# Attention scores moved from fp32 matmuls to stacked fp16 high and low parts, with the key mask added by a separate one-row bf16 matmul

A Trainium2 kernel in raw Bass, reviewed for correctness before it was run.

## The reference

~~~python
import numpy as np
import jax
import jax.numpy as jnp
def _softmax(x, axis=-1):
    return jax.nn.softmax(x, axis=axis)
def _gelu(x):
    return jax.nn.gelu(x, approximate=True)
def _silu(x):
    return jax.nn.silu(x)
def _sigmoid(x):
    return jax.nn.sigmoid(x)
def _layernorm(x, axis=-1, eps=1e-05):
    m = jnp.mean(x, axis=axis, keepdims=True)
    v = jnp.var(x, axis=axis, keepdims=True)
    return (x - m) / jnp.sqrt(v + eps)
def _scatter_add(tgt, idx, src, axis=0):
    return tgt.at[idx].add(src)
def _segment_sum(src, seg, n):
    return jax.ops.segment_sum(src, seg, n)
kernel_name = 'mk_cond_resid_d2_seqx_r2_dbef81'
def setup_inputs(seed: int=0):
    np.random.seed(seed)
    _w = jnp.asarray
    def _rec_inputs():
        import jax
        import jax.numpy as jnp
        _rk = jax.random.key(seed)
        x = 7.22e-05 + 1 * jax.random.normal(jax.random.fold_in(_rk, 1), (8, 512, 1024), jnp.float32)
        _lenS = 512 - jax.random.randint(jax.random.fold_in(_rk, 7), (8,), 0, max(1, 512 // 4) + 1, jnp.int32)
        _lenS2 = 512 - jax.random.randint(jax.random.fold_in(_rk, 8), (8,), 0, max(1, 512 // 4) + 1, jnp.int32)
        cond_2048 = jax.random.bernoulli(jax.random.fold_in(_rk, 11), 0.8975, (8, 1024)).astype(jnp.float32)
        return (x, cond_2048)
    x, cond_2048 = _rec_inputs()
    def _L0_cond_setup():
        import math
        import jax, jax.numpy as jnp
        import numpy as np
        ENCODER_SIZE = 512
        NUM_HEADER = 16
        DK = ENCODER_SIZE // NUM_HEADER
        B, S = (4, 1024)
        key = jax.random.key(seed)
        kx, km, kq, kk, kv, ko = jax.random.split(key, 6)
        x = jax.random.normal(kx, (B, ENCODER_SIZE, S), dtype=jnp.float32)
        mask = (jax.random.uniform(km, (B, S)) < 0.9).astype(jnp.float32)
        lim = math.sqrt(6.0 / (ENCODER_SIZE + DK))
        Wq = jax.random.uniform(kq, (NUM_HEADER, ENCODER_SIZE, DK), minval=-lim, maxval=lim, dtype=jnp.float32)
        Wk = jax.random.uniform(kk, (NUM_HEADER, ENCODER_SIZE, DK), minval=-lim, maxval=lim, dtype=jnp.float32)
        Wv = jax.random.uniform(kv, (NUM_HEADER, ENCODER_SIZE, DK), minval=-lim, maxval=lim, dtype=jnp.float32)
        limo = math.sqrt(6.0 / ENCODER_SIZE)
        Wo = jax.random.uniform(ko, (ENCODER_SIZE, ENCODER_SIZE), minval=-limo, maxval=limo, dtype=jnp.float32)
        return {'x': x, 'mask': mask, 'Wq': Wq, 'Wk': Wk, 'Wv': Wv, 'Wo': Wo}
    _L0_cond_all = _L0_cond_setup()
    _L0_cond_in = {k: v for k, v in _L0_cond_all.items() if k in ('Wq', 'Wk', 'Wv', 'Wo')}
    del _L0_cond_all
    def _L1_cond_setup():
        import jax, jax.numpy as jnp
        import numpy as np
        DT = 0.01
        EPSILON = 0.08
        ALPHA = 0.7
        BETA = 0.8
        CLAMP = 20.0
        B, T, N = (128, 128, 1024)
        def _derivative(q, p, drive, coupling, bias):
            i_couple = jnp.tanh(q) @ coupling.T
            dq = q - q ** 3 / 3.0 - p + drive + i_couple + bias
            dp = EPSILON * (q + ALPHA - BETA * p)
            return (dq, dp)
        def _rk4_step(q, p, drive, coupling, bias):
            dq1, dp1 = _derivative(q, p, drive, coupling, bias)
            dq2, dp2 = _derivative(q + 0.5 * DT * dq1, p + 0.5 * DT * dp1, drive, coupling, bias)
            dq3, dp3 = _derivative(q + 0.5 * DT * dq2, p + 0.5 * DT * dp2, drive, coupling, bias)
            dq4, dp4 = _derivative(q + DT * dq3, p + DT * dp3, drive, coupling, bias)
            q_next = q + DT / 6.0 * (dq1 + 2 * dq2 + 2 * dq3 + dq4)
            p_next = p + DT / 6.0 * (dp1 + 2 * dp2 + 2 * dp3 + dp4)
            q_next = jnp.clip(q_next, -CLAMP, CLAMP)
            p_next = jnp.clip(p_next, -CLAMP, CLAMP)
            return (q_next, p_next)
        key = jax.random.key(seed)
        k1, k2, k3, k4 = jax.random.split(key, 4)
        return {'q0': jax.random.normal(k1, (B, N), dtype=jnp.float32), 'p0': jax.random.normal(k2, (B, N), dtype=jnp.float32), 'input_drive_seq': jax.random.normal(k3, (B, T, N), dtype=jnp.float32), 'coupling': jax.random.normal(k4, (N, N), dtype=jnp.float32) * 0.01, 'bias': jnp.zeros((N,), dtype=jnp.float32)}
    _L1_cond_all = _L1_cond_setup()
    _L1_cond_in = {k: v for k, v in _L1_cond_all.items() if k in ('coupling', 'bias')}
    del _L1_cond_all
    return {'x': x, 'cond_2048': cond_2048, 'L0_cond_Wq': _L0_cond_in['Wq'], 'L0_cond_Wk': _L0_cond_in['Wk'], 'L0_cond_Wv': _L0_cond_in['Wv'], 'L0_cond_Wo': _L0_cond_in['Wo'], 'L1_cond_coupling': _L1_cond_in['coupling'], 'L1_cond_bias': _L1_cond_in['bias']}
def reference(x, cond_2048, L0_cond_Wq, L0_cond_Wk, L0_cond_Wv, L0_cond_Wo, L1_cond_coupling, L1_cond_bias):
    import jax
    import jax.numpy as jnp
    def _L0_cond_ref(x, mask, Wq, Wk, Wv, Wo):
        import math
        import jax, jax.numpy as jnp
        import numpy as np
        ENCODER_SIZE = 512
        NUM_HEADER = 16
        DK = ENCODER_SIZE // NUM_HEADER
        B, S = (4, 1024)
        num_header = Wq.shape[0]
        dk = Wq.shape[2]
        sqrt_dk_inv = 1.0 / math.sqrt(dk)
        xt = jnp.transpose(x, (0, 2, 1))
        q = xt @ Wq[1]
        k = xt @ Wk[1]
        v = xt @ Wv[1]
        scores = jnp.einsum('bqd,bkd->bqk', q, k) * sqrt_dk_inv
        hmask = mask[:, None, :]
        vmask = mask[:, :, None]
        scores = scores * hmask + (1.0 - hmask) * -1e+30
        attn = jax.nn.softmax(scores, axis=2) * vmask
        head = attn @ v
        heads = jnp.tile(head, (1, 1, num_header))
        out = heads @ Wo
        return jnp.transpose(out, (0, 2, 1))
    def _L1_cond_ref(q0, p0, input_drive_seq, coupling, bias):
        import jax, jax.numpy as jnp
        import numpy as np
        DT = 0.01
        EPSILON = 0.08
        ALPHA = 0.7
        BETA = 0.8
        CLAMP = 20.0
        B, T, N = (128, 128, 1024)
        def _derivative(q, p, drive, coupling, bias):
            i_couple = jnp.tanh(q) @ coupling.T
            dq = q - q ** 3 / 3.0 - p + drive + i_couple + bias
            dp = EPSILON * (q + ALPHA - BETA * p)
            return (dq, dp)
        def _rk4_step(q, p, drive, coupling, bias):
            dq1, dp1 = _derivative(q, p, drive, coupling, bias)
            dq2, dp2 = _derivative(q + 0.5 * DT * dq1, p + 0.5 * DT * dp1, drive, coupling, bias)
            dq3, dp3 = _derivative(q + 0.5 * DT * dq2, p + 0.5 * DT * dp2, drive, coupling, bias)
            dq4, dp4 = _derivative(q + DT * dq3, p + DT * dp3, drive, coupling, bias)
            q_next = q + DT / 6.0 * (dq1 + 2 * dq2 + 2 * dq3 + dq4)
            p_next = p + DT / 6.0 * (dp1 + 2 * dp2 + 2 * dp3 + dp4)
            q_next = jnp.clip(q_next, -CLAMP, CLAMP)
            p_next = jnp.clip(p_next, -CLAMP, CLAMP)
            return (q_next, p_next)
        drive_tbn = jnp.swapaxes(input_drive_seq, 0, 1)
        def scan_fn(carry, drive):
            q, p = carry
            q, p = _rk4_step(q, p, drive, coupling, bias)
            return ((q, p), q)
        (_, _), q_trace_tbn = jax.lax.scan(scan_fn, (q0, p0), drive_tbn)
        return jnp.swapaxes(q_trace_tbn, 0, 1)
    x = x + _L0_cond_ref(x, cond_2048, L0_cond_Wq, L0_cond_Wk, L0_cond_Wv, L0_cond_Wo)
    x = x + _L1_cond_ref(cond_2048, cond_2048, x, L1_cond_coupling, L1_cond_bias)
    return x
_drawn_inputs = setup_inputs
def setup_inputs(seed=0):
    import zlib
    import numpy as np
    out = dict(_drawn_inputs(seed))
    spreads = {'L1_cond_bias': (0.0, 0.1)}
    factors = {}
    for name, (base, spread) in spreads.items():
        noise = np.random.default_rng([zlib.crc32(name.encode()), seed]).standard_normal(out[name].shape)
        drawn = base * np.exp(spread * noise) if base else spread * noise
        out[name] = jnp.asarray(drawn.astype(out[name].dtype))
    for name, factor in factors.items():
        out[name] = (out[name] * factor).astype(out[name].dtype)
    return out
~~~

## The kernel before

This version passed the check below.

Parts that the change does not touch are left out, as marked.

~~~python
import concourse.bass as bass
from concourse import mybir
from contextlib import ExitStack
import struct
F32 = mybir.dt.float32
F16 = mybir.dt.float16
I32 = mybir.dt.int32
ALU = mybir.AluOpType
ACT = mybir.ActivationFunctionType
AX = mybir.AxisListType
P = 128
B = 8
T = 512
N = 1024
NC = N // P
KT = T // P
DK = 32
VROW = 2 * DK
COLS = NC * B
BANK = 512
NBANK = 8
HALVES = N // BANK
TILES = BANK // P
MASKED = -1e30
DT, EPS, ALPHA, BETA, CLAMP = 0.01, 0.08, 0.7, 0.8, 20.0
SHIFT = ALPHA / BETA
STAGES = 4
STEPS = T
RISE = DT / 2 * EPS
STEP = [DT / 2, DT / 2, DT, DT / 6]
THIRD = 5592405 / 2 ** 24
# ... lines 32 to 34 left out
P_SUM = [(k == 0) + 2 * G1[k] + 2 * G2[k] + G3[k] for k in range(3)]
Q_SUM = [-DT * RISE * G2[0], 1 - DT * RISE * G2[1], 2 - DT * RISE * G2[2]]
def single(x):
    return struct.unpack("f", struct.pack("f", x))[0]
CURVE = single(-STEP[3] / 3)
OFFSET = single((STEP[3] + THIRD) / CURVE)
Q_STEP = [single(THIRD * Q_SUM[1]), single(Q_SUM[2] / Q_SUM[1])]
Q_KEPT = 1 - THIRD - Q_STEP[0] - Q_STEP[0] * Q_STEP[1] - (CURVE * OFFSET - STEP[3] - THIRD)
P_ALL = 1 + P_SUM[1] + P_SUM[2]
Y_PART = single(1 + DT * RISE * G1[1])
CHUNKS = [(0, 3), (3, 8)]
NCH = len(CHUNKS)
ORDER = [(0, 0), (0, 1), (1, 0), (1, 1)]
PARTS = 2
FIRST, REST = range(PARTS)
SQ = 32
STRIPS = P // SQ
ROWS = PARTS * B
PE_STAGES = 2
UNROLLED = 2
TANH_EXP = 12
TANH_SCALE = 2.0 ** TANH_EXP
COUP_EXP = 14
UNIT_EXP = TANH_EXP + COUP_EXP
FORECASTS = [1.0, 1.5, 2.0]
DRIVE_LOADS = 8
MATRICES = 4
FILLED = MATRICES + 8
STORE_STEPS = 32
def build(nc, x, x_pt, cond, cond_p, wq, wk, wv, wo, coupling_t, bias_p, out_pt):
    ctx = ExitStack()
    with ctx:
        def sb(name, shape, dt=F32):
            return ctx.enter_context(nc.sbuf_tensor(name, shape, dt))
        def sem(name):
            return ctx.enter_context(nc.semaphore(name))
        drive = sb("drive", [P, T + 3, COLS])
        steps = drive[:, 1:1 + T, :]
        drive_cols = drive[:, :, :].rearrange("p t c -> p (t c)")
        coup = sb("coup", [P, NC, PARTS, STRIPS, NC, SQ], F16)
        tanh_parts = sb("tanh_parts", [P, 2, NC, ROWS], F16)
        xb = sb("xb", [P, KT, N])
        w_qkv = sb("w_qkv", [P, KT, 3 * DK])
        q_aug = sb("q_aug", [P, N])
        k_aug = sb("k_aug", [P, N])
        head_t = sb("head_t", [P, BANK])
        wo_sum = sb("wo_sum", [P, T])
        mask_v = sb("mask_v", [P, N])
        mask_bc = mask_v[0:DK + 1, :]
        v_t = mask_v[VROW:VROW + DK, :]
        v_sb = sb("v_sb", [P, NC, DK])
        stack_sum = v_sb[:, 0:STRIPS, :]
        probs = sb("probs", [P, 2, N])
        probs_t = sb("probs_t", [P, NC, BANK])
        neg_max = sb("neg_max", [P, NC])
        row_sum = sb("row_sum", [P, NC])
        inv_sum = sb("inv_sum", [P, NC])
        row_scale = sb("row_scale", [P, NC])
        ident = sb("ident", [P, P])
        stack = sb("stack", [P, P // DK, DK])
        ones_row = sb("ones_row", [1, P])
        col_max = sb("col_max", [P, NC])
        all_max = sb("all_max", [P, 1])
        top = sb("top", [1, 1])
        power = sb("power", [P, 1])
        inv_power = sb("inv_power", [P, 1])
        coup_scale = sb("coup_scale", [P, 1])
        cond_sb = sb("cond_sb", [P, NC, B])
        bias_sb = sb("bias_sb", [P, NC])
        xb_cols = xb[:, :, :].rearrange("p c n -> p (c n)")
        turned_sums = xb_cols[:, 0:NC * SQ].rearrange("p (c r) -> p c r", r=SQ)
# ... lines 106 to 141 left out
        ps = ctx.enter_context(nc.psum_tensor("ps", [P, NBANK, BANK], F32))
        score_ps = [ps[:, 0:2, :].rearrange("p a n -> p (a n)"), ps[:, 2:4, :].rearrange("p a n -> p (a n)")]
        turn_ps = [ps[:, 4, :], ps[:, 5, :]]
        head_ps = ps[:, 6, :]
        out_ps = [ps[:, 7, :], ps[:, 6, :]]
        qkv_ps = score_ps[0]
        small_ps = ps[:, 7, :]
        coup_loaded = [sem(f"coup_loaded{c}") for c in range(NC)]
        consts_loaded = sem("consts_loaded")
        wo_loaded = sem("wo_loaded")
        drive_loaded = sem("drive_loaded")
        x_loaded = sem("x_loaded")
        mask_loaded = sem("mask_loaded")
        stored = sem("stored")
        pool_ready = sem("pool_ready")
        stack_ready = sem("stack_ready")
        wo_summed = sem("wo_summed")
        wo_ready = sem("wo_ready")
        maxes_ready = sem("maxes_ready")
        max_turned = sem("max_turned")
        top_ready = sem("top_ready")
        max_spread = sem("max_spread")
        scale_ready = sem("scale_ready")
        unit_ready = sem("unit_ready")
        coup_high = sem("coup_high")
        coup_low = sem("coup_low")
        setup = sem("setup")
        qkv_done = sem("qkv_done")
        q_ready = sem("q_ready")
        k_ready = sem("k_ready")
        v_copied = sem("v_copied")
        mask_row_ready = sem("mask_row_ready")
        v_turned = sem("v_turned")
        v_ready = sem("v_ready")
        scores_done = sem("scores_done")
        max_ready = sem("max_ready")
        probs_ready = sem("probs_ready")
        turned = [sem("turned0"), sem("turned1")]
        turned_copied = [sem("turned_copied0"), sem("turned_copied1")]
        head_done = sem("head_done")
        head_ready = sem("head_ready")
        inv_ready = sem("inv_ready")
        row_scale_ready = sem("row_scale_ready")
        out_done = sem("out_done")
        out_added = sem("out_added")
        product_done = [sem(f"product_done{j}") for j in range(NCH)]
        product_turned = [sem(f"product_turned{j}") for j in range(NCH)]
        q_next = [sem(f"q_next{j}") for j in range(NCH)]
        tanh_ready = [sem(f"tanh_ready{j}") for j in range(NCH)]
        parts_ready = [sem(f"parts_ready{j}") for j in range(NCH)]
        start_ready = sem("start_ready")
        start_done = sem("start_done")
# ... lines 194 to 228 left out
        def _(sp):
            for i, w in enumerate((wq, wk, wv)):
                sp.dma_start(w_qkv[:, :, DK * i:DK * (i + 1)],
                             w.rearrange("(c p) d -> p c d", p=P)).then_inc(consts_loaded, 16)
            sp.dma_start(cond_sb[:, :, :], cond_p).then_inc(consts_loaded, 16)
            sp.dma_start(bias_sb[:, :], bias_p).then_inc(consts_loaded, 16)
            def load(b):
                wait_if_any(sp, qkv_done, b)
                sp.dma_start(xb[:, :, :], x[bass.ds(b, 1), :, :].rearrange("o (c p) n -> p (o c) n", p=P))\
                  .then_inc(x_loaded, 16)
                wait_if_any(sp, k_ready, b)
                wait_if_any(sp, mask_row_ready, b)
                sp.dma_start(mask_bc[:, :], cond[bass.ds(b, 1), :].broadcast_to([DK + 1, N]))\
                  .then_inc(mask_loaded, 16)
            load(0)
            for c in range(NC):
                sp.dma_start(coup_stage(c), coupling_t[P * c:P * (c + 1), :]).then_inc(coup_loaded[c], 16)
            for i in range(DRIVE_LOADS):
                if i == DRIVE_LOADS - DRIVE_LOADS // 4:
                    sp.wait_ge(coup_high, NC)
                    sp.wait_ge(coup_low, NC)
                s = slice(i * T // DRIVE_LOADS, (i + 1) * T // DRIVE_LOADS)
                sp.dma_start(steps[:, s, :], x_pt[:, s, :]).then_inc(drive_loaded, 16)
            with sp.Fori(1, B) as b:
                load(b)
            with sp.Fori(0, T // STORE_STEPS) as i:
                sp.wait_ge(traced, i * STORE_STEPS + (1 + STORE_STEPS))
                sp.dma_start(out_pt[:, bass.ds(i * STORE_STEPS, STORE_STEPS), :],
                             steps[:, bass.ds(i * STORE_STEPS, STORE_STEPS), :]).then_inc(stored, 16)
            sp.wait_ge(stored, 16 * (T // STORE_STEPS))
        @block.gpsimd
        def _(pool):
            nc.gpsimd.memset(ident[:, :], 0.0).then_inc(pool_ready, 1)
            pool.wait_ge(pool_ready, 1)
            nc.gpsimd.memset(stack[:, :, :], 0.0).then_inc(pool_ready, 1)
            pool.wait_ge(pool_ready, 2)
            nc.gpsimd.affine_select(out=ident[:, :], in_=ident[:, :], compare_op=ALU.not_equal, fill=1.0,
                                    base=0, pattern=[[-1, P]], channel_multiplier=1).then_inc(pool_ready, 1)
            pool.wait_ge(pool_ready, 3)
            nc.gpsimd.affine_select(out=stack[:, :, :], in_=stack[:, :, :], compare_op=ALU.not_equal,
                                    fill=1.0, base=0, pattern=[[-DK, P // DK], [-1, DK]],
                                    channel_multiplier=1).then_inc(pool_ready, 1)
            fills = [(wo_sum[:, :], 0.0), (ones_row[:, :], 1.0), (head_t[:, :], 0.0),
                     (q_aug[:, :], 0.0), (k_aug[:, :], 0.0), (q_aug[DK:DK + 1, :], 1.0),
                     (drive[:, 0, :], 0.0), (drive[:, 1 + T:3 + T, :], 0.0)]
            for i, (buffer, value) in enumerate(fills):
                pool.wait_ge(pool_ready, 4 + i)
                nc.gpsimd.memset(buffer, value).then_inc(pool_ready, 1)
        @block.scalar
        def _(act):
            act.dma_start(probs[:, :, :].rearrange("p a (c n) -> p (a c) n", n=T),
                          wo.rearrange("(c p) n -> p c n", p=P)).then_inc(wo_loaded, 16)
            def copy_turned(b, t):
                act.wait_ge(turned[1], b * NC + (t + 1))
                q0 = P * (t % TILES)
                if t % TILES == 0:
                    wait_if_any(act, head_done, b * HALVES + t // TILES)
                nc.scalar.activation(probs_t[:, 4:8, q0:q0 + P],
                                     turn_ps[1].rearrange("p (k q) -> p k q", q=P), ACT.Copy)\
                  .then_inc(turned_copied[1], 1)
            def copy_q_v(b):
                act.wait_ge(qkv_done, b + 1)
                nc.scalar.activation(q_aug[0:DK, :], qkv_ps[0:DK, :], ACT.Copy).then_inc(q_ready, 1)
                nc.scalar.activation(v_t[:, :], qkv_ps[2 * DK:3 * DK, :], ACT.Copy).then_inc(v_copied, 1)
            def copy_head(b, half):
                act.wait_ge(head_done, b * HALVES + (half + 1))
                wait_if_any(act, out_done, b * NC + TILES * half)
                nc.scalar.activation(head_t[:, :], head_ps, ACT.Copy).then_inc(head_ready, 1)
            def attend(b, more):
                for t in range(NC):
                    act.wait_ge(max_ready, b * NC + (t + 1))
                    if t < 2:
                        wait_if_any(act, turned[1], b * NC)
                    else:
                        act.wait_ge(turned[1], b * NC + (t - 1))
                    nc.scalar.activation(probs[:, t % 2, :], score_ps[t % 2], ACT.Exp,
                                         bias=neg_max[:, t:t + 1],
                                         accum_out=row_sum[:, t:t + 1]).then_inc(probs_ready, 1)
                    if t == TILES + 1:
                        copy_head(b, 0)
                    if t >= 1:
                        copy_turned(b, t - 1)
                if more:
                    copy_q_v(b + 1)
                copy_turned(b, NC - 1)
                copy_head(b, 1)
            act.wait_ge(pool_ready, FILLED)
            copy_q_v(0)
            act.wait_ge(scale_ready, 1)
            for c in range(NC):
                for g in range(STRIPS):
                    last = nc.scalar.activation(coup[:, c, 0, g, :, :], coup_strip(c, g), ACT.Copy,
                                                scale=coup_scale[:, 0:1])
                last.then_inc(coup_high, 1)
            attend(0, True)
            with act.Fori(1, B - 1) as b:
                attend(b, True)
            attend(B - 1, False)
            def tanh(q, j, count):
                act.wait_ge(q_next[j], count)
                nc.scalar.activation(cols(tanh_sb, CHUNKS[j]), cols(q, CHUNKS[j]), ACT.Tanh, scale=unit_of[1.0])\
                  .then_inc(tanh_ready[j], 1)
            def first_part_as_now(parity, j, count):
                act.wait_ge(tanh_ready[j], count)
                nc.scalar.activation(tanh_part(parity, j, FIRST), by_block(tanh_sb, CHUNKS[j]), ACT.Copy,
                                     scale=TANH_SCALE).then_inc(parts_ready[j], 1)
            def first_part_from_forecast(parity, factor, forecasts, made):
                act.wait_ge(forecast_ready, forecasts)
                nc.scalar.activation(tanh_hat[:, :], forecast[:, :], ACT.Tanh, scale=unit_of[factor])\
                  .then_inc(hat_ready, 1)
                act.wait_ge(hat_ready, forecasts)
                act.wait_ge(parts_ready[NCH - 1], act.snap(made * PARTS))
                for j in range(NCH):
                    nc.scalar.activation(tanh_part(parity, j, FIRST), by_block(tanh_hat, CHUNKS[j]), ACT.Copy,
                                         scale=TANH_SCALE).then_inc(parts_ready[j], 1)
            unit_of = {}
            act.wait_ge(unit_ready, 1)
            for i, factor in enumerate(FORECASTS):
                unit_of[factor] = act.alloc_register(f"unit{i}")
                act.load(unit_of[factor], unit[0:1, i:i + 1].bitcast(I32))
            for j in range(NCH):
                tanh(q_st[0], j, 1)
            for j in range(NCH):
                act.wait_ge(tanh_ready[j], 1)
                nc.scalar.activation(tanh_part(1, j, FIRST), by_block(tanh_sb, CHUNKS[j]), ACT.Copy,
                                     scale=TANH_SCALE).then_inc(start_ready, 1)
            for j in range(NCH):
                first_part_as_now(0, j, 1)
            nc.scalar.activation(square[:, :], q_st[0][:, :], ACT.Square, scale=unit_of[1.0]).then_inc(square_ready, 1)
            with act.Fori(1, 1 + STAGES * STEPS, STAGES * UNROLLED) as now:
                for u in range(STAGES * UNROLLED):
                    s = u % STAGES
                    following = (s + 1) % STAGES
                    parity = following % 2
                    made = act.snap(now + 1)
                    q = q_st[following] if following else q_raw
                    for j in range(NCH):
# ... lines 366 to 368 left out
                    if following == 0:
                        act.wait_ge(side_ready, now)
                    nc.scalar.activation(square[:, :], q_st[following][:, :], ACT.Square, scale=unit_of[1.0]).then_inc(square_ready, 1)
                    if following % 2 == 1:
                        first_part_from_forecast(1 - parity, 2.0 if following == 1 else 1.5, act.snap(made >> 1), made)
                    if s == 0:
                        nc.scalar.activation(q_share[:, :], q_st[0][:, :], ACT.Copy, scale=Q_KEPT)\
                          .then_inc(q_share_ready, STAGES)
                        nc.scalar.activation(q_part[:, :], q_st[1][:, :], ACT.Copy, scale=1 - Y_PART)\
                          .then_inc(q_part_ready, STAGES)
                    now = made
        @block.tensor
        def _(pe):
            pe.wait_ge(stack_ready, 1)
            pe.wait_ge(wo_loaded, 16)
            wo_rows = probs[:, :, :].rearrange("p a (c n) -> p (a c) n", n=T)
            for c in range(KT):
                last = nc.tensor.matmul(head_ps, stack_sum[:, :, :].rearrange("p g d -> p (g d)"), wo_rows[:, c, :],
                                        start=(c == 0), stop=(c == KT - 1))
            last.then_inc(wo_summed, 1)
            def scores(b, t):
                if t == 1:
                    wait_if_any(pe, probs_ready, b * NC)
                if t >= 2:
                    pe.wait_ge(probs_ready, b * NC + (t - 1))
                for h in range(HALVES):
                    last = nc.tensor.matmul(score_ps[t % 2][:, BANK * h:BANK * (h + 1)],
                                            q_aug[:, P * t:P * (t + 1)], k_aug[:, BANK * h:BANK * (h + 1)],
                                            start=True, stop=True)
                last.then_inc(scores_done, 1)
            def turn(b, t):
                pe.wait_ge(probs_ready, b * NC + (t + 1))
                for h in range(2):
                    if t == 0 and h == 0:
                        pe.wait_ge(v_ready, b + 1)
                    elif t == 0:
                        wait_if_any(pe, turned_copied[h], b * NC)
                    else:
                        pe.wait_ge(turned_copied[h], b * NC + t)
                    for k in range(4):
                        kb = 4 * h + k
                        last = nc.tensor.transpose(turn_ps[h][:, P * k:P * (k + 1)],
                                                   probs[:, t % 2, P * kb:P * (kb + 1)], ident[:, :])
                    last.then_inc(turned[h], 1)
            def head(b, half):
                for h in range(2):
                    pe.wait_ge(turned_copied[h], b * NC + TILES * (half + 1))
                if half == 0:
                    wait_if_any(pe, out_added, b * NC)
                else:
                    pe.wait_ge(out_added, b * NC + TILES)
                for k in range(NC):
                    g = k % STRIPS
                    last = nc.tensor.matmul(head_ps[DK * g:DK * (g + 1), :], v_sb[:, k, :], probs_t[:, k, :],
                                            start=(k < STRIPS), stop=(k >= NC - STRIPS),
                                            tile_position=(0, DK * g), skip_group_check=True)
                last.then_inc(head_done, 1)
            def output(b, t):
                pe.wait_ge(head_ready, b * HALVES + (t // TILES + 1))
                if t % TILES >= 2:
                    pe.wait_ge(out_added, b * NC + (t - 1))
                q0 = P * (t % TILES)
                nc.tensor.matmul(out_ps[t % 2], head_t[:, q0:q0 + P], wo_sum[:, :], start=True, stop=True)\
                  .then_inc(out_done, 1)
            def project(b):
                pe.wait_ge(x_loaded, b * 16 + 16)
                if not isinstance(b, int) or b > 0:
                    pe.wait_ge(probs_ready, b * NC - 1)
                for h in range(HALVES):
                    for c in range(KT):
                        last = nc.tensor.matmul(qkv_ps[0:3 * DK, BANK * h:BANK * (h + 1)], w_qkv[:, c, :],
                                                xb[:, c, BANK * h:BANK * (h + 1)],
                                                start=(c == 0), stop=(c == KT - 1))
                last.then_inc(qkv_done, 1)
            def attend(b, more):
                pe.wait_ge(v_copied, b + 1)
                wait_if_any(pe, turned_copied[0], b * NC)
                pe.wait_ge(q_ready, b + 1)
                pe.wait_ge(k_ready, b + 1)
                pe.wait_ge(mask_row_ready, b + 1)
                scores(b, 0)
                for c in range(NC):
                    last = nc.tensor.transpose(turn_ps[0][:, DK * c:DK * (c + 1)],
                                               v_t[:, P * c:P * (c + 1)],
                                               ident[VROW:VROW + DK, VROW:VROW + DK])
                last.then_inc(v_turned, 1)
                for t in range(1, NC):
                    scores(b, t)
                    if t == TILES + 1:
                        head(b, 0)
                    turn(b, t - 1)
                    if t > TILES + 1:
                        output(b, t - TILES - 2)
                if more:
                    project(b + 1)
                turn(b, NC - 1)
                for t in range(2, TILES):
                    output(b, t)
                head(b, 1)
                for t in range(TILES, NC):
# ... lines 469 to 471 left out
            pe.wait_ge(maxes_ready, 2)
            pe.wait_ge(pool_ready, FILLED)
            nc.tensor.transpose(small_ps[0:1, 0:P], all_max[:, :], ident[:, :]).then_inc(max_turned, 1)
            pe.wait_ge(top_ready, 1)
            nc.tensor.matmul(small_ps[:, 0:1], ones_row[:, :], top[:, :], start=True, stop=True)\
              .then_inc(max_spread, 1)
            pe.wait_ge(wo_ready, 1)
            attend(0, True)
            with pe.Fori(1, B - 1) as b:
                attend(b, True)
            attend(B - 1, False)
            def products(s, kj, j, begins, ends):
                n0, n1 = CHUNKS[j]
                for k in range(*CHUNKS[kj]):
                    for part in range(PARTS):
                        for g in range(STRIPS):
                            last = nc.tensor.matmul(
                                product(s, j)[SQ * g:SQ * g + ROWS, :],
                                tanh_parts[:, s % 2, k, :],
                                coup[:, k, part, g, n0:n1, :].rearrange("p c i -> p (c i)"),
                                start=begins and k == CHUNKS[kj][0] and part == 0,
                                stop=ends and k == CHUNKS[kj][1] - 1 and part == PARTS - 1,
                                tile_position=(0, SQ * g), skip_group_check=True)
                return last
            pe.wait_ge(start_ready, NCH + 1)
# ... lines 497 to 499 left out
            with pe.Fori(PARTS, PARTS * (1 + STAGES * STEPS), PARTS * PE_STAGES) as parts:
                for s in range(PE_STAGES):
                    seen = [False] * NCH
                    left = [NCH] * NCH
                    for place, (kj, j) in enumerate(ORDER):
                        if not seen[kj]:
                            pe.wait_ge(parts_ready[kj], parts)
                            seen[kj] = True
                        left[j] -= 1
                        last = products(s, kj, j, left[j] == NCH - 1, left[j] == 0)
# ... lines 510 to 515 left out
        def _(dve):
            V = nc.vector
            def axpy(out, a, factor, c, op1=ALU.add):
                return V.scalar_tensor_tensor(out=out, in0=a, scalar=factor, in1=c, op0=ALU.mult, op1=op1)
            dve.wait_ge(pool_ready, MATRICES)
            for g in range(STRIPS):
                last = V.tensor_reduce(stack_sum[:, g, :], stack[:, :, :].rearrange("p i d -> p d i"), AX.X, ALU.add)
            last.then_inc(stack_ready, 1)
            dve.wait_ge(wo_summed, 1)
            dve.wait_ge(pool_ready, MATRICES + 1)
            V.tensor_copy(wo_sum[:, :], head_ps).then_inc(wo_ready, 1)
            def row_max(b, t):
                dve.wait_ge(scores_done, b * NC + (t + 1))
                V.tensor_reduce(neg_max[:, t:t + 1], score_ps[t % 2], AX.X, ALU.max, negate=True)\
                 .then_inc(max_ready, 1)
            def copy_turned_low(b, t):
                dve.wait_ge(turned[0], b * NC + (t + 1))
                q0 = P * (t % TILES)
                if t % TILES == 0:
                    wait_if_any(dve, head_done, b * HALVES + t // TILES)
                V.tensor_copy(probs_t[:, 0:4, q0:q0 + P], turn_ps[0].rearrange("p (k q) -> p k q", q=P))\
                 .then_inc(turned_copied[0], 1)
            def scale_rows(b, half):
                r = slice(TILES * half, TILES * (half + 1))
                dve.wait_ge(probs_ready, b * NC + TILES * (half + 1))
                V.reciprocal(inv_sum[:, r], row_sum[:, r]).then_inc(inv_ready, 1)
                dve.wait_ge(inv_ready, b * HALVES + (half + 1))
                V.tensor_tensor(row_scale[:, r].rearrange("p (c o) -> p c o", o=1),
                                inv_sum[:, r].rearrange("p (c o) -> p c o", o=1),
                                cond_sb[:, r, bass.ds(b, 1)], ALU.mult).then_inc(row_scale_ready, 1)
            def add_output(b, t):
                dve.wait_ge(out_done, b * NC + (t + 1))
                dve.wait_ge(row_scale_ready, b * HALVES + (t // TILES + 1))
                column = steps[:, :, bass.ds(b + B * t, 1)].rearrange("p t o -> p (t o)")
                axpy(column, out_ps[t % 2], row_scale[:, t:t + 1], column).then_inc(out_added, 1)
            dve.wait_ge(consts_loaded, 16 * 5)
            dve.wait_ge(pool_ready, FILLED)
            def scale_k(b):
                dve.wait_ge(qkv_done, b + 1)
                dve.wait_ge(mask_loaded, b * 16 + 16)
                axpy(k_aug[0:DK, :], qkv_ps[DK:2 * DK, :], DK ** -0.5, mask_bc[0:DK, :], ALU.mult)\
                    .then_inc(k_ready, 1)
                V.tensor_scalar(k_aug[DK:DK + 1, :], mask_bc[DK:DK + 1, :], -MASKED, MASKED, ALU.mult, ALU.add)\
                 .then_inc(mask_row_ready, 1)
            def attend(b, more):
                dve.wait_ge(v_turned, b + 1)
                V.tensor_copy(v_sb[:, :, :].rearrange("p c d -> p (c d)"), turn_ps[0][:, 0:NC * DK])\
                 .then_inc(v_ready, 1)
                for t in range(NC):
                    row_max(b, t)
                    if t >= 1:
                        copy_turned_low(b, t - 1)
                    if t == TILES + 1:
                        scale_rows(b, 0)
                    if t > TILES + 1:
                        if isinstance(b, int) and b == 0:
                            dve.wait_ge(drive_loaded, 16 * DRIVE_LOADS)
                        add_output(b, t - TILES - 2)
                if more:
                    scale_k(b + 1)
                copy_turned_low(b, NC - 1)
                for t in range(2, TILES):
                    add_output(b, t)
                scale_rows(b, 1)
                for t in range(TILES, NC):
                    add_output(b, t)
            for c in range(NC):
                dve.wait_ge(coup_loaded[c], 16)
                last = V.tensor_reduce(col_max[:, c:c + 1], coup_stage(c), AX.X, ALU.max,
                                       apply_absolute_value=True)
            last.then_inc(maxes_ready, 1)
            dve.wait_ge(maxes_ready, 1)
# ... lines 588 to 599 left out
            dve.wait_ge(setup, 3)
            V.tensor_scalar(coup_scale[:, :], inv_power[:, :], 2.0 ** COUP_EXP, None, ALU.mult)\
             .then_inc(scale_ready, 1)
            dve.wait_ge(scale_ready, 1)
            for c in range(NC):
                dve.wait_ge(coup_high, c + 1)
                for g in range(STRIPS):
                    last = V.scalar_tensor_tensor(out=coup[:, c, 1, g, :, :], in0=coup_strip(c, g),
                                                  scalar=coup_scale[:, 0:1], in1=coup[:, c, 0, g, :, :],
                                                  op0=ALU.mult, op1=ALU.subtract)
                last.then_inc(coup_low, 1)
            attend(0, True)
            with dve.Fori(1, B - 1) as b:
                attend(b, True)
            attend(B - 1, False)
            for i, factor in enumerate(FORECASTS):
                last = V.tensor_scalar(unit[:, i:i + 1], power[:, :], factor * 2.0 ** -UNIT_EXP, None, ALU.mult)
            last.then_inc(unit_ready, 1)
            last = V.tensor_scalar(inv_unit[:, :], inv_power[:, :], 2.0 ** UNIT_EXP, None, ALU.mult)
            for i, bound in enumerate([-CLAMP, CLAMP, -CLAMP - SHIFT, CLAMP - SHIFT]):
                last = V.tensor_scalar(bounds[:, i:i + 1], inv_power[:, :], 2.0 ** UNIT_EXP, single(bound),
                                       ALU.mult, ALU.mult)
            last.then_inc(setup, 1)
            V.memset(ps[:, 0:2 * NCH, :].rearrange("p a n -> p (a n)"), 0.0)
            V.memset(tanh_parts[:, 1, :, B * REST:B * (REST + 1)], 0.0).then_inc(start_ready, 1)
            dve.wait_ge(setup, 4)
            V.tensor_scalar(q_st[0][:, :], cond_sb[:, :, :].rearrange("p c b -> p (c b)"), inv_unit[:, 0:1], None,
                            ALU.mult)
            V.tensor_scalar(p_st[:, :], cond_sb[:, :, :].rearrange("p c b -> p (c b)"), -SHIFT, inv_unit[:, 0:1],
                            ALU.add, ALU.mult)
# ... lines 630 to 636 left out
            for j in range(NCH):
                V.engine_nop().then_inc(q_next[j], 1)
            V.tensor_scalar(bias_b[:, :], y[:, :], inv_unit[:, 0:1], None, ALU.mult).then_inc(setup, 1)
            dve.wait_ge(setup, 7)
            axpy(drive_b[1][:, :], steps[:, 1, :], inv_unit[:, 0:1], bias_b[:, :])
            axpy(drive_b[0][:, :], steps[:, 0, :], inv_unit[:, 0:1], bias_b[:, :]).then_inc(setup, 1)
            dve.wait_ge(setup, 8)
            V.tensor_tensor(drive_p[:, :], drive_b[0][:, :], p_st[:, :], ALU.subtract).then_inc(setup, 1)
            def turn_product(s, j, now):
                dve.wait_ge(product_done[j], now)
# ... lines 647 to 653 left out
            def rest_of(parity, j, made):
                dve.wait_ge(tanh_ready[j], made)
                axpy(tanh_part(parity, j, REST), by_block(tanh_sb, CHUNKS[j]), TANH_SCALE,
                     tanh_part(1 - parity, j, FIRST), ALU.subtract).then_inc(parts_ready[j], 1)
            def cubic_of(stage, made):
                dve.wait_ge(square_ready, made)
# ... lines 660 to 668 left out
            def z_of_first():
                return axpy(z[:, :], drive_p[:, :], DT / 2, q_st[0][:, :]).then_inc(z_ready, 1)
            def z_of_second():
                axpy(z2[:, :], g0[:, :], -DT / 2 * RISE, z[:, :]).then_inc(z_ready, 1)
            def y_of():
                axpy(y[:, :], drive_p[:, :], DT / Y_PART, q_st[0][:, :]).then_inc(side_ready, 1)
            def y_less_g0():
                axpy(y_less[:, :], g0[:, :], -DT * RISE * G1[0] / Y_PART, y[:, :])
            def z_of_third(now):
                dve.wait_ge(q_part_ready, now)
                axpy(z3[:, :], y_less[:, :], Y_PART, q_part[:, :]).then_inc(z_ready, 1)
            def q_sum_g0():
                axpy(q_sum[0][:, :], g0[:, :], Q_SUM[0] / (DT / 2), drive_p[:, :])
            def q_sum_r1():
                axpy(q_sum[1][:, :], q_sum[0][:, :], DT / 2 / Q_SUM[1], q_st[1][:, :]).then_inc(side_ready, 1)
            def q_sum_r2(now):
                dve.wait_ge(side_ready, now)
                axpy(q_sum[2][:, :], q_st[2][:, :], Q_STEP[1], q_sum[1][:, :])
            def z_without_last(now):
                dve.wait_ge(q_share_ready, now)
                axpy(z_rest[:, :], q_sum[2][:, :], Q_STEP[0], q_share[:, :]).then_inc(z_ready, 1)
            def forecast_third(made):
                dve.wait_ge(q_next[NCH - 1], made)
                axpy(forecast[:, :], q_st[0][:, :], -0.5, q_st[1][:, :]).then_inc(forecast_ready, 1)
            def drive_step_of(now_at):
                V.tensor_tensor(drive_step[:, :], drive_b[1 - now_at][:, :], drive_b[now_at][:, :], ALU.subtract)
            def less_q_of():
                axpy(less_q[:, :], drive_step[:, :], DT, q_st[0][:, :], ALU.subtract)
            def forecast_first(made):
                dve.wait_ge(q_next[NCH - 1], made)
                axpy(forecast[:, :], less_q[:, :], 1 / 3, q_st[3][:, :]).then_inc(forecast_ready, 1)
            def g0_of():
                axpy(g0[:, :], p_st[:, :], -BETA, q_st[0][:, :])
# ... lines 702 to 707 left out
            def p_sum_q3(made):
                dve.wait_ge(q_next[NCH - 1], made)
                axpy(p_sum[3][:, :], q_st[3][:, :], 1 / P_ALL, p_sum[2][:, :]).then_inc(side_ready, 1)
            def p_next(now):
                dve.wait_ge(side_ready, now)
# ... lines 713 to 723 left out
            def trace(at):
                at = drive_cols[:, bass.ds(at, COLS)]
                axpy(at, q_st[0][:, :], unit[:, 0:1], at).then_inc(traced, 1)
            dve.wait_ge(setup, 9)
            z_of_first()
# ... lines 729 to 740 left out
            base_of(0, 1)
            axpy(g0[:, :], p_st[:, :], -BETA, q_st[0][:, :]).then_inc(setup, 1)
            dve.wait_ge(setup, 11)
            drive_step_of(0)
# ... lines 745 to 828 left out
def kernel(x, cond_2048, L0_cond_Wq, L0_cond_Wk, L0_cond_Wv, L0_cond_Wo, L1_cond_coupling, L1_cond_bias):
# ... lines 830 to 848 left out
    args = [nc.dram_tensor(f"in_{k}", a.shape, mybir.dt.from_np(a.dtype), kind="ExternalInput").ap()
            for k, a in arrays.items()]
    out = nc.dram_tensor("out_pt", (P, T, COLS), F32, kind="ExternalOutput").ap()
# ... lines 852 to 856 left out
~~~

## The change

The score product `q·k` is to run as one full-height fp16 matmul in place of an fp32 one. Each of q and the scaled k is split into an fp16 high part and an fp16 remainder, and the four cross terms are stacked on the 128 contraction rows as `HH`, `HL`, `LH` and `LL`, so precision stays close to fp32. The mask bias of 0 or -1e30 no longer fits as a 33rd fp16 row, so a one-row bf16 matmul of ones against `mask_row` adds it to the same PSUM group. The Scalar and Vector engines share the splitting, and the new buffers take the same SBUF space as the old pair.

~~~diff
--- before.py
+++ after.py
@@ -3,8 +3,9 @@
 from contextlib import ExitStack
 import struct
 F32 = mybir.dt.float32
 F16 = mybir.dt.float16
+BF16 = mybir.dt.bfloat16
 I32 = mybir.dt.int32
 ALU = mybir.AluOpType
 ACT = mybir.ActivationFunctionType
 AX = mybir.AxisListType
@@ -58,9 +59,9 @@
 UNIT_EXP = TANH_EXP + COUP_EXP
 FORECASTS = [1.0, 1.5, 2.0]
 DRIVE_LOADS = 8
 MATRICES = 4
-FILLED = MATRICES + 8
+FILLED = MATRICES + 6
 STORE_STEPS = 32
 def build(nc, x, x_pt, cond, cond_p, wq, wk, wv, wo, coupling_t, bias_p, out_pt):
     ctx = ExitStack()
     with ctx:
@@ -74,10 +75,16 @@
         coup = sb("coup", [P, NC, PARTS, STRIPS, NC, SQ], F16)
         tanh_parts = sb("tanh_parts", [P, 2, NC, ROWS], F16)
         xb = sb("xb", [P, KT, N])
         w_qkv = sb("w_qkv", [P, KT, 3 * DK])
-        q_aug = sb("q_aug", [P, N])
-        k_aug = sb("k_aug", [P, N])
+        q_stack = sb("q_stack", [P, N], F16)
+        k_stack = sb("k_stack", [P, N], F16)
+        k_work = sb("k_work", [P, N])
+        k_scaled = k_work[DK:2 * DK, :]
+        narrow_row = k_work[0:1, :].bitcast(BF16)
+        mask_row = narrow_row[:, 0:N]
+        ones_bf = narrow_row[:, N:N + P]
+        HH, HL, LH, LL = (slice(DK * i, DK * (i + 1)) for i in range(4))
         head_t = sb("head_t", [P, BANK])
         wo_sum = sb("wo_sum", [P, T])
         mask_v = sb("mask_v", [P, N])
         mask_bc = mask_v[0:DK + 1, :]
@@ -166,10 +173,14 @@
         coup_high = sem("coup_high")
         coup_low = sem("coup_low")
         setup = sem("setup")
         qkv_done = sem("qkv_done")
-        q_ready = sem("q_ready")
+        q_high = sem("q_high")
+        q_low = sem("q_low")
         k_ready = sem("k_ready")
+        k_high = sem("k_high")
+        k_low = sem("k_low")
+        stacks_ready = sem("stacks_ready")
         v_copied = sem("v_copied")
         mask_row_ready = sem("mask_row_ready")
         v_turned = sem("v_turned")
         v_ready = sem("v_ready")
@@ -268,9 +279,9 @@
             nc.gpsimd.affine_select(out=stack[:, :, :], in_=stack[:, :, :], compare_op=ALU.not_equal,
                                     fill=1.0, base=0, pattern=[[-DK, P // DK], [-1, DK]],
                                     channel_multiplier=1).then_inc(pool_ready, 1)
             fills = [(wo_sum[:, :], 0.0), (ones_row[:, :], 1.0), (head_t[:, :], 0.0),
-                     (q_aug[:, :], 0.0), (k_aug[:, :], 0.0), (q_aug[DK:DK + 1, :], 1.0),
+                     (ones_bf[:, :], 1.0),
                      (drive[:, 0, :], 0.0), (drive[:, 1 + T:3 + T, :], 0.0)]
             for i, (buffer, value) in enumerate(fills):
                 pool.wait_ge(pool_ready, 4 + i)
                 nc.gpsimd.memset(buffer, value).then_inc(pool_ready, 1)
@@ -285,12 +296,22 @@
                     wait_if_any(act, head_done, b * HALVES + t // TILES)
                 nc.scalar.activation(probs_t[:, 4:8, q0:q0 + P],
                                      turn_ps[1].rearrange("p (k q) -> p k q", q=P), ACT.Copy)\
                   .then_inc(turned_copied[1], 1)
-            def copy_q_v(b):
+            def high_parts(b):
                 act.wait_ge(qkv_done, b + 1)
-                nc.scalar.activation(q_aug[0:DK, :], qkv_ps[0:DK, :], ACT.Copy).then_inc(q_ready, 1)
+                nc.scalar.activation(q_stack[HH, :], qkv_ps[0:DK, :], ACT.Copy).then_inc(q_high, 1)
+                act.wait_ge(k_ready, b + 1)
+                nc.scalar.activation(k_stack[HH, :], k_scaled, ACT.Copy).then_inc(k_high, 1)
+            def high_again_and_v(b):
+                nc.scalar.activation(q_stack[HL, :], qkv_ps[0:DK, :], ACT.Copy)
+                nc.scalar.activation(k_stack[LH, :], k_scaled, ACT.Copy)
                 nc.scalar.activation(v_t[:, :], qkv_ps[2 * DK:3 * DK, :], ACT.Copy).then_inc(v_copied, 1)
+            def low_again(b):
+                act.wait_ge(q_low, b + 1)
+                nc.scalar.activation(q_stack[LL, :], q_stack[LH, :], ACT.Copy)
+                act.wait_ge(k_low, b + 1)
+                nc.scalar.activation(k_stack[LL, :], k_stack[HL, :], ACT.Copy).then_inc(stacks_ready, 1)
             def copy_head(b, half):
                 act.wait_ge(head_done, b * HALVES + (half + 1))
                 wait_if_any(act, out_done, b * NC + TILES * half)
                 nc.scalar.activation(head_t[:, :], head_ps, ACT.Copy).then_inc(head_ready, 1)
@@ -308,13 +329,19 @@
                         copy_head(b, 0)
                     if t >= 1:
                         copy_turned(b, t - 1)
                 if more:
-                    copy_q_v(b + 1)
+                    high_parts(b + 1)
                 copy_turned(b, NC - 1)
+                if more:
+                    high_again_and_v(b + 1)
                 copy_head(b, 1)
+                if more:
+                    low_again(b + 1)
             act.wait_ge(pool_ready, FILLED)
-            copy_q_v(0)
+            high_parts(0)
+            high_again_and_v(0)
+            low_again(0)
             act.wait_ge(scale_ready, 1)
             for c in range(NC):
                 for g in range(STRIPS):
                     last = nc.scalar.activation(coup[:, c, 0, g, :, :], coup_strip(c, g), ACT.Copy,
@@ -391,11 +418,15 @@
                     wait_if_any(pe, probs_ready, b * NC)
                 if t >= 2:
                     pe.wait_ge(probs_ready, b * NC + (t - 1))
                 for h in range(HALVES):
+                    nc.tensor.matmul(score_ps[t % 2][:, BANK * h:BANK * (h + 1)],
+                                     q_stack[:, P * t:P * (t + 1)], k_stack[:, BANK * h:BANK * (h + 1)],
+                                     start=True, stop=False)
+                for h in range(HALVES):
                     last = nc.tensor.matmul(score_ps[t % 2][:, BANK * h:BANK * (h + 1)],
-                                            q_aug[:, P * t:P * (t + 1)], k_aug[:, BANK * h:BANK * (h + 1)],
-                                            start=True, stop=True)
+                                            ones_bf[:, :], mask_row[:, BANK * h:BANK * (h + 1)],
+                                            start=False, stop=True)
                 last.then_inc(scores_done, 1)
             def turn(b, t):
                 pe.wait_ge(probs_ready, b * NC + (t + 1))
                 for h in range(2):
@@ -442,10 +473,9 @@
                 last.then_inc(qkv_done, 1)
             def attend(b, more):
                 pe.wait_ge(v_copied, b + 1)
                 wait_if_any(pe, turned_copied[0], b * NC)
-                pe.wait_ge(q_ready, b + 1)
-                pe.wait_ge(k_ready, b + 1)
+                pe.wait_ge(stacks_ready, b + 1)
                 pe.wait_ge(mask_row_ready, b + 1)
                 scores(b, 0)
                 for c in range(NC):
                     last = nc.tensor.transpose(turn_ps[0][:, DK * c:DK * (c + 1)],
@@ -552,12 +582,16 @@
             dve.wait_ge(pool_ready, FILLED)
             def scale_k(b):
                 dve.wait_ge(qkv_done, b + 1)
                 dve.wait_ge(mask_loaded, b * 16 + 16)
-                axpy(k_aug[0:DK, :], qkv_ps[DK:2 * DK, :], DK ** -0.5, mask_bc[0:DK, :], ALU.mult)\
+                axpy(k_scaled, qkv_ps[DK:2 * DK, :], DK ** -0.5, mask_bc[0:DK, :], ALU.mult)\
                     .then_inc(k_ready, 1)
-                V.tensor_scalar(k_aug[DK:DK + 1, :], mask_bc[DK:DK + 1, :], -MASKED, MASKED, ALU.mult, ALU.add)\
+                V.tensor_scalar(mask_row[:, :], mask_bc[0:1, :], -MASKED, MASKED, ALU.mult, ALU.add)\
                  .then_inc(mask_row_ready, 1)
+                dve.wait_ge(q_high, b + 1)
+                V.tensor_tensor(q_stack[LH, :], qkv_ps[0:DK, :], q_stack[HH, :], ALU.subtract).then_inc(q_low, 1)
+                dve.wait_ge(k_high, b + 1)
+                V.tensor_tensor(k_stack[HL, :], k_scaled, k_stack[HH, :], ALU.subtract).then_inc(k_low, 1)
             def attend(b, more):
                 dve.wait_ge(v_turned, b + 1)
                 V.tensor_copy(v_sb[:, :, :].rearrange("p c d -> p (c d)"), turn_ps[0][:, 0:NC * DK])\
                  .then_inc(v_ready, 1)
~~~

## The check

The check is the build for the chip, then a run in the instruction-level simulator with its race detector on. The run must end, and the outputs must be finite and agree with the reference within bounds. The ways it can end:

A. it passes
B. a data race: two accesses to the same memory (SBUF, PSUM or DRAM) that nothing orders, a PSUM bank conflict among them
C. a semaphore race: a wait that different increments can meet, or an increment or clear that is not ordered with a wait and can change what the wait sees
D. deadlock or hang: instructions wait on each other for ever, whether the build finds the cycle, the simulator stops, or the run times out
E. NaN or inf turns up in an output or on the way
F. wrong values: finite, but they differ from the reference by more than the check allows
G. a read of memory that was never written or still holds another tile's data, or an access out of bounds
H. the build refuses the kernel: no space, an operand or instruction that the hardware rules do not allow, or a check of the builder such as low-precision accumulation
I. the chip stops the program with an error

## The review, before the run

**Least trusted: the low part of k in `scale_k`.** The line is `V.tensor_tensor(k_stack[HL, :], k_scaled, k_stack[HH, :], ALU.subtract)`.
- `k_scaled = k_work[DK:2 * DK, :]` is SBUF and starts at partition 32.
- `k_stack[HH, :]` is SBUF and starts at partition 0.

This is one `tensor_tensor` with two SBUF inputs in different quadrants. The Trainium skill's page "VectorE: DVE Perf Modes" says the compiler back end compares the start partitions of a `tensor_tensor`'s SBUF inputs. It refuses the instruction with NCC_IBIR297 when they differ. On the chip, the same shape can hang together with a later Vector instruction.

No Vector instruction shown in the old code has this shape. The old `axpy(k_aug[0:DK, :], qkv_ps[DK:2 * DK, :], …, mask_bc[0:DK, :])` mixes partitions 32 and 0, but one operand is PSUM. The new q line is safe for the same reason: `qkv_ps[0:DK, :]` is PSUM. The k line has no such protection, and because row 0 of `k_work` went to the mask and `k_scaled` moved to row 32, its two inputs start in different quadrants.

**Second suspect: PSUM banks 0 and 1, quadrant 0.** Vector reads `qkv_ps[0:DK, :]` for `q_stack[LH]` after `q_high`. Scalar reads the same region again in `nc.scalar.activation(q_stack[HL, :], qkv_ps[0:DK, :], ACT.Copy)`. Between `q_high` and that read, Scalar waits only on `k_ready` and, inside the loop, `turned[1]`. Both can be met before Vector's read ends, and `q_low` is waited on only later, in `low_again`. The skill's page "PSUM — Partial Sum Buffer" counts reads by two engines on one bank and quadrant as a collision. If the build let the kernel through, the race detector could stop here. The other pairs use different quadrants: k is in 1, v in 2.

**Checked and safe**
- Stack pairing: q holds high, high, low, low, and k holds high, low, high, low. All four products appear, and all 128 rows are written.
- Fills: four increments plus six fills is 10, equal to `FILLED`. `wo_sum` is still the first fill, as `MATRICES + 1` needs.
- Space: 2 KiB + 2 KiB + 4 KiB per partition replaces 4 + 4.
- `k_work` row 0: 1024 mask elements and 128 ones fit in 2048 bf16 elements and do not overlap.
- Stack reuse: `high_parts(b+1)` waits for `qkv_done`, which PE raises after every score matmul of b.
- `mask_row` reuse: `row_max(b, 7)` waits for `scores_done`, now on the last mask matmul, before `scale_k(b+1)` writes the row.
- `qkv_ps` reuse: PE waits for `v_copied`, `stacks_ready` and `mask_row_ready`. `stacks_ready` follows Scalar's waits on `q_low` and `k_low`, which cover Vector's reads.
- `k_scaled`: Vector's read follows `k_high`, which follows `k_ready`.
- Deadlock: Scalar raises `q_high`, Vector raises `k_ready`, Scalar raises `k_high`, Vector raises `k_low`. Vector raises `k_ready` before it waits for `q_high`, so there is no cycle. PE's `turn(b, 7)` needs only copies and an `Exp` made before the exchange. Before batch 0, `scale_k(0)` must lie in the omitted lines ahead of `scale_ready`, because the lines from there to `attend(0, True)` are all shown.
- Semaphores: each new one has a single producer and one increment per batch.
- Accumulation: the two halves open groups in separate banks, and each mask matmul continues its own bank.
- Numerics: q has standard deviation about 1.4 and scaled k about 0.24. The fp16 remainders leave about 1e-7 of absolute error. bf16 holds 0 and -1e30 well enough.

The widening-count `bitcast(BF16)` is a small builder risk.

A 4%, B 20%, C 1%, D 2%, E 1%, F 2%, G 1%, H 68%, I 1%

Forecast: H

## The result

The version failed with a data race.

~~~text
PsumBankConflict: PSUM bank conflict (core 0): Activation READ(ps) and the earlier DVE READ(ps) both use PSUM bank 0, partitions 0-31, and nothing orders them: the earlier instruction is DVE instruction #17 and engine Activation is only synchronized with DVE instructions through #15. Two engines may not access one 2048-byte PSUM bank within the same 32-partition quadrant at the same time, reads included and whether or not their bytes overlap (here partitions 0-31 on DVE and 0-31 on Activation): the bank is one single-ported RAM per partition and the hardware does not arbitrate. On trn2 the NEFF runs to completion and NRT reports TRAINIUM_NC_ERROR_TYPE_PSUM_COLLISION (NRT_EXEC_COMPLETED_WITH_ERR, code 1004), a colliding read can return corrupted data and a colliding Activation or DVE write is mostly dropped; measured for every pairing of a PE write, an Activation read or write and a DVE read or write in one block, clean across quadrants and across banks. Order the two with a semaphore wait, or put them on different banks. (neuron-cc's scheduler fences such pairs, in a pass concourse does not run; Tile serializes the accesses to each PSUM bank.)
Prior Instruction I-1588 : DVE TensorTensor wait:S[q_high]>=1 out=[dt.float16@q_stack_set+65536:[[1024, 32], [1, 1024]]] in=[dt.float32@ps_set:[[4096, 32], [1, 1024]], dt.float16@q_stack_set:[[1024, 32], [1, 1024]]] op=AluOpType.subtract  update:S[q_low]++1
Current Instruction I-154 : ACT Activation out=[dt.float16@q_stack_set+32768:[[1024, 32], [1, 1024]]] in=[dt.float32@ps_set:[[4096, 32], [1, 1024]], 0, 1, 0] func=ActivationFunctionType.Copy 
~~~

## The repair

A later version passed the same check. Against the failing version:

~~~diff
--- before.py
+++ after.py
@@ -297,19 +297,20 @@
                 nc.scalar.activation(probs_t[:, 4:8, q0:q0 + P],
                                      turn_ps[1].rearrange("p (k q) -> p k q", q=P), ACT.Copy)\
                   .then_inc(turned_copied[1], 1)
             def high_parts(b):
                 act.wait_ge(qkv_done, b + 1)
                 nc.scalar.activation(q_stack[HH, :], qkv_ps[0:DK, :], ACT.Copy).then_inc(q_high, 1)
                 act.wait_ge(k_ready, b + 1)
                 nc.scalar.activation(k_stack[HH, :], k_scaled, ACT.Copy).then_inc(k_high, 1)
             def high_again_and_v(b):
-                nc.scalar.activation(q_stack[HL, :], qkv_ps[0:DK, :], ACT.Copy)
+                act.wait_ge(q_high, b + 1)
+                nc.scalar.activation(q_stack[HL, :], q_stack[HH, :], ACT.Copy)
                 nc.scalar.activation(k_stack[LH, :], k_scaled, ACT.Copy)
                 nc.scalar.activation(v_t[:, :], qkv_ps[2 * DK:3 * DK, :], ACT.Copy).then_inc(v_copied, 1)
             def low_again(b):
                 act.wait_ge(q_low, b + 1)
                 nc.scalar.activation(q_stack[LL, :], q_stack[LH, :], ACT.Copy)
                 act.wait_ge(k_low, b + 1)
                 nc.scalar.activation(k_stack[LL, :], k_stack[HL, :], ACT.Copy).then_inc(stacks_ready, 1)
             def copy_head(b, half):
                 act.wait_ge(head_done, b * HALVES + (half + 1))
~~~

## Why

The failing pair is one read of `qkv_ps[0:DK, :]` on each of two engines.

- Vector, in `scale_k`: `V.tensor_tensor(q_stack[LH, :], qkv_ps[0:DK, :], q_stack[HH, :], ALU.subtract)`.
- Scalar, in `high_again_and_v`: `nc.scalar.activation(q_stack[HL, :], qkv_ps[0:DK, :], ACT.Copy)`.

`qkv_ps` is `score_ps[0]`, which is `ps[:, 0:2, :]`, so both read banks 0 and 1 on partitions 0-31.

The message identifies them exactly. A row of `q_stack` has 1024 fp16 elements. The output offset 65536 is row 64, which is `LH`. The offset 32768 is row 32, which is `HL`. The wait `S[q_high]>=1` is `b + 1` with `b` equal to 0, so this is the first batch.

The order of events in that batch:

1. Scalar copies `q_stack[HH]` and raises `q_high`. This orders Scalar's first read before Vector's read.
2. Vector writes `k_scaled` and raises `k_ready`, writes `mask_row`, and then issues the q subtraction.
3. Scalar waits for `k_ready`, copies `k_stack[HH]`, and reads `qkv_ps[0:DK, :]` again.

In step 3 the last thing Scalar knows of Vector is `k_ready`. The message says the same: synchronized through #15, while the conflicting instruction is #17. Counting in `scale_k`, the `k_scaled` operation, the mask row and the q subtraction are three consecutive instructions, so they fit #15, #16 and #17. The wait that would cover #17 is `act.wait_ge(q_low, b + 1)`, but it stands in `low_again`, after the read.

The old code had no such pair. Scalar read quadrants 0 and 2 of `qkv_ps` and Vector read only quadrant 1. The change gave Vector a read in quadrant 0 and Scalar a second one there.

The later batches have the same gap by reading. `copy_turned(b, NC - 1)` stands between the two calls, but its `turned[1]` wait leads back only to Vector work issued before `scale_k(b + 1)`. The run stopped before any such trip.

The repair's effective line is `nc.scalar.activation(q_stack[HL, :], q_stack[HH, :], ACT.Copy)`. Scalar's second read of q now goes to SBUF, so between `q_high` and the batch's first `Exp`, which waits for `max_ready`, Scalar no longer touches banks 0 and 1 in quadrant 0. Its remaining read of `qkv_ps` in that span is v, in quadrant 2. This is a cure, because the conflicting access is gone. The value is unchanged, since `q_stack[HH]` already holds the fp16 rounding of the same data.

The added `act.wait_ge(q_high, b + 1)` does not order Scalar against Vector. It orders Scalar's read of `q_stack[HH]` after Scalar's own write of it, which the new source makes necessary. Moving the q_low wait ahead of the old PSUM read would also order the pair, at the cost of a stall (not run).

The two-quadrant subtraction `V.tensor_tensor(k_stack[HL, :], k_scaled, k_stack[HH, :], ALU.subtract)` has nothing to do with this failure. The repair does not touch it, and the repaired version passed.

## On a chip

Yes, it would do harm whenever the two reads are in the same bank at the same time. The Trainium skill's page "PSUM — Partial Sum Buffer" reports that a ScalarE read with a VectorE read on one bank and quadrant raised `PSUM_COLLISION` on 20 of 20 executes, ending with status 1004 and mostly wrong data for the readers. Nothing in the code keeps these two reads apart, but this kernel's timing on a chip was not run.

## The review in hindsight

The review named the cause and chose another letter. Its second suspect gives the exact pair, the bank and quadrant, the waits that do not help, and that `q_low` "is waited on only later, in `low_again`". It gave B 20% and H 68%.

The step that went wrong was "It refuses the instruction with NCC_IBIR297 when they differ", carried over to this check. It took the compiler back end's rule, as the page states it, to be applied to this line in the check's build without support for that. The page states the rule for that back end only, and nothing printed showed the check applying it. The repaired version keeps the line and passed.

The accompanying hang claim was not worked through the page's model either. In the loop, the Vector instruction after the k subtraction is `copy_turned_low(b, NC - 1)`. Its output starts in quadrant 0, while `k_stack[HL]` starts in quadrant 1. The model counts that instruction as held, so it shows no hang there.

The PSUM pair needed no assumption about the build. The visible waits alone showed that nothing ordered it, and the review had already found them. Its "the race detector could stop here" was too weak for that finding.

## What to carry to other kernels

When a second engine gets a new read of a PSUM region, list every access to that bank and 32-partition quadrant on each engine, reads included. For each pair, find the wait that covers it, and check that the wait stands before the access and not after it. If a copy of the value already sits in SBUF, reading that copy takes this access out of PSUM, but a read of it, even on the same engine, still needs a wait or an explicit drain that covers the producer's write. A rule that a page states for the compiler back end is not by itself proof that a given check refuses a particular line, and one such line passing the check does not lift the rule.
